# A change to a kernel

A Trainium2 kernel in raw Bass. Each change is traced through the code before it is run; then its result is given, and at the end why.

## The inputs

The reference program's inputs, by name, type and shape:

~~~text
x: float32 [8, 512, 256]
ctx_1024: float32 [8, 512, 256]
L0_attn_w_q: float32 [16, 64, 256]
L0_attn_w_k: float32 [16, 64, 256]
L0_attn_w_v: float32 [16, 64, 256]
L0_attn_w_o: float32 [1024, 256]
L0_xattn_Wq: float32 [256, 256]
L0_xattn_Wk: float32 [256, 256]
L0_xattn_Wv: float32 [256, 256]
L0_ffn_g1: float32 [256]
L0_ffn_g2: float32 [256]
L0_ffn_Wq: float32 [256, 256]
L0_ffn_Wkc: float32 [64, 256]
L0_ffn_Wvc: float32 [64, 256]
L0_ffn_Wo: float32 [256, 256]
L0_ffn_Wr: float32 [8, 256]
L0_ffn_expert_bias: float32 [8]
L0_ffn_sW1: float32 [256, 256]
L0_ffn_sW2: float32 [256, 256]
L0_ffn_sW3: float32 [256, 256]
L0_ffn_eW1: float32 [8, 256, 256]
L0_ffn_eW2: float32 [8, 256, 256]
L0_ffn_eW3: float32 [8, 256, 256]
~~~

## The kernel

This version passes the check below. Parts that the changes do not touch are left out, as marked.

~~~python
from contextlib import ExitStack
import numpy as np
import concourse.bass as bass
from concourse import mybir
F32 = mybir.dt.float32
F16 = mybir.dt.float16
BF16 = mybir.dt.bfloat16
ALU = mybir.AluOpType
ACT = mybir.ActivationFunctionType
AX = mybir.AxisListType
ds = bass.ds
P = 128
T = 512
C = 256
CK = C // P
TT = T // P
WS = 16.0
LN_EPS = 1e-5
NEG = -1e30
class Stage:
    def __init__(self, nc, mem, keep, prefix):
        self.nc, self.mem, self.keep, self.prefix = nc, mem, keep, prefix
        self.ahead = {}
        self.turn = self.sem("turn")
    def sb(self, name, shape, dt):
        return self.mem.enter_context(self.nc.sbuf_tensor(f"{self.prefix}_{name}", shape, dt))
    def ps(self, name):
        return self.mem.enter_context(self.nc.psum_tensor(f"{self.prefix}_{name}", [P, T], F32))
    def sem(self, name, ahead=0):
        s = self.keep.enter_context(self.nc.semaphore(f"{self.prefix}_{name}"))
        self.ahead[s] = ahead
        return s
# ... lines 33 to 36 left out
    def wait(self, eng, s, value, apart=False):
        if isinstance(value, int) and value <= 0:
            return
        eng.wait_ge(s, value + self.ahead.get(s, 0))
        if apart and not isinstance(value, int):
            eng.sem_inc(self.turn, 1)
def split_terms(w_hi, w_lo, x_hi, x_lo):
    return ((w_hi, x_hi), (w_lo, x_hi), (w_hi, x_lo))
class Consts:
    def __init__(self, nc, ctx):
        def sb(name, shape, dt):
            return ctx.enter_context(nc.sbuf_tensor(name, shape, dt))
        self.id32 = sb("id32", [P, P], F32)
        self.id16 = sb("id16", [P, P], F16)
# ... lines 51 to 54 left out
        self.sem = ctx.enter_context(nc.semaphore("consts_ready"))
# ... lines 56 to 64 left out
        eng.affine_select(out=self.mask_qk[:, :], in_=self.mask_qk[:, :], compare_op=ALU.is_ge, fill=NEG,
                          base=0, pattern=[[-1, P]], channel_multiplier=1).then_inc(self.sem, 1)
        eng.affine_select(out=self.mask_kq[:, :], in_=self.mask_kq[:, :], compare_op=ALU.is_ge, fill=NEG,
                          base=0, pattern=[[1, P]], channel_multiplier=-1).then_inc(self.sem, 1)
        eng.memset(self.neg_half[:, :], -0.5).then_inc(self.sem, 1)
class Weights:
    def __init__(self, st, chunks, buffers, width):
# ... lines 72 to 74 left out
        self.hi_done, self.done = st.sem("w_hi"), st.sem("w_split")
# ... lines 76 to 81 left out
    def load(self, eng, i):
        self.st.wait(eng, self.done, i + 1 - self.buffers)
        eng.dma_start(self.staged(i), self.chunks[i][0]).then_inc(self.landed[i % self.buffers], 16)
    def high(self, eng, i):
        _, hi, _, gain = self.chunks[i]
        self.st.wait(eng, self.landed[i % self.buffers], 16 * (i // self.buffers + 1))
        eng.activation(hi, self.staged(i), ACT.Copy, scale=WS if gain is None else gain).then_inc(self.hi_done, 1)
    def low(self, eng, i):
        _, hi, lo, gain = self.chunks[i]
        self.st.wait(eng, self.landed[i % self.buffers], 16 * (i // self.buffers + 1))
        self.st.wait(eng, self.hi_done, i + 1)
        eng.scalar_tensor_tensor(out=lo, in0=self.staged(i), scalar=WS if gain is None else gain, in1=hi,
                                 op0=ALU.mult, op1=ALU.subtract).then_inc(self.done, 1)
    def ready(self, eng, n):
        self.st.wait(eng, self.done, n)
def self_attention(nc, keep, mem, k, x_res, x_dram, wqk_dram, wv_dram, wo_dram, B):
    H, D = 16, 64
    GH = 4
# ... lines 100 to 103 left out
    sb, ps, sem, wait = st.sb, st.ps, st.sem, st.wait
    wqk = [sb(f"wqk_{n}", [P, CK * 2 * F], F16) for n in ("hi", "lo")]
    wv = [sb(f"wv_{n}", [P, CK * F], F16) for n in ("hi", "lo")]
    wo = [sb(f"wo_{n}", [P, F // P * C], F16) for n in ("hi", "lo")]
# ... lines 108 to 115 left out
        for hi, lo, dram in (wqk4, (*wv, wv_dram)):
# ... lines 117 to 126 left out
    xn16 = [sb(f"xn_{n}", [P, TT, C], F16) for n in ("hi", "lo")]
    xT = [sb(f"xT_{n}", [P, CK, T], F16) for n in ("hi", "lo")]
    nat = [sb(f"nat_{n}", [P, 2, T], F16) for n in ("q", "k")]
    QA, QB, KA, KB = (sb(n, [P, 2, 2, 2, T], F16) for n in ("QA", "QB", "KA", "KB"))
    V = sb("V", [P, 2, TT, GH, P], F32)
# ... lines 132 to 137 left out
    YT = [sb(f"YT_{n}", [P, F // P, T], F16) for n in ("hi", "lo")]
    pp = [ps("pp0"), ps("pp1")]
    pm = [ps("pm0"), ps("pm1")]
    pS = [ps("pS0"), ps("pS1")]
    pa = [ps("pa0"), ps("pa1")]
# ... lines 143 to 145 left out
    s_qk, s_hi, s_lo = sem("qk"), sem("hi"), sem("lo")
# ... lines 147 to 164 left out
        kc, at = SLOTS[sl][-1]
        return at + T - P * kc
    def tasks(front, back, wo=None, norm=None):
# ... lines 168 to 182 left out
        for i, (j, sl) in enumerate([(j, sl) for j in range(GH) for sl in range(NS)]):
# ... lines 184 to 203 left out
            if scale is not None:
                bk("SCALE", scale)
                scale = None
            if prev is not None and prev[1] == NS - 1:
                bk("NORM", prev[0])
                scale = prev[0]
# ... lines 210 to 323 left out
    def act_step(eng, name, bg, *a):
# ... lines 325 to 329 left out
        if name == "L4":
            wait(eng, s_xn, TT * (b + 1))
            wait(eng, s_xt, 2 * b)
            eng.activation(xn16[0][:, :, :], xn[:, :, :], ACT.Copy).then_inc(s_xhi, 1)
        if name == "QK":
# ... lines 335 to 339 left out
            eng.activation(nat[qk][:, pair, :], pp[c % 2][:, :], ACT.Copy, scale=1 / WS).then_inc(s_hi, 1)
# ... lines 341 to 347 left out
        if name == "NM":
            wait(eng, s_nt, u + 1)
            wait(eng, s_nd[1 - par], 32 * (2 * b + g // 2 + par))
            eng.activation(NMT[:, :], pm[0][0:16, 0:P], ACT.Copy).then_inc(s_ne, 1)
        if name == "S":
# ... lines 353 to 357 left out
            eng.activation(PR[:, i % 4, 0:n], pS[i % 2][:, 0:n], ACT.Exp, scale=SCALE).then_inc(s_e, 1)
        if name == "NORM":
# ... lines 360 to 365 left out
            eng.activation(RS[outs, :], pa[j % 2][sums, :], ACT.Ln).then_inc(s_ln, 1)
            wait(eng, s_ln, GH * u + j + 1)
            eng.activation(RS[outs, :], RS[outs, :], ACT.Exp, scale=-1.0).then_inc(s_rc, 1)
    def dve_step(eng, name, bg, *a):
# ... lines 370 to 384 left out
        if name == "L3":
            wait(eng, s_rstd, b + 1)
            wait(eng, s_xlo, b)
            for t in range(TT):
                eng.tensor_scalar(xn[:, t, :], x_res[:, ds(b * TT + t, 1), :], mv[:, t, 0:1], rstd[:, t:t + 1],
                                  ALU.subtract, ALU.mult).then_inc(s_xn, 1)
# ... lines 391 to 397 left out
        if name == "QK":
            c, = a
            qk, pair = c // 2, c % 2
            wait(eng, s_hi, 4 * u + c + 1)
            if c == 0:
                wait(eng, s_s, US * (u - 1))
            for side in range(2):
                rows = slice(side * D, (side + 1) * D)
# ... lines 406 to 418 left out
        if name == "SCALE":
# ... lines 420 to 425 left out
            eng.tensor_tensor(Y[outs, pair, :], pa[j % 2][outs, :], RS[outs, :], ALU.mult).then_inc(s_y, 1)
        if name == "WO":
            for h in range(2):
                wait(eng, s_wo, 2 * b + h + 1)
                xr = x_res[:, ds(b * TT + 2 * h, 2), :]
                eng.scalar_tensor_tensor(out=xr, in0=pp[h][:, :].rearrange("p (t c) -> p t c", t=2), scalar=1 / WS,
                                         in1=xr, op0=ALU.mult, op1=ALU.add).then_inc(s_xr, 1)
# ... lines 433 to 436 left out
    def pool_step(eng, name, bg, *a):
# ... lines 438 to 442 left out
        if name == "L4":
            wait(eng, s_xhi, b + 1)
            wait(eng, s_xt, 2 * b)
            eng.tensor_tensor(xn16[1][:, :, :], xn[:, :, :], xn16[0][:, :, :], ALU.subtract).then_inc(s_xlo, 1)
        if name == "SCALE" and a[0] % 2 == 1:
# ... lines 448 to 453 left out
            eng.tensor_tensor(YT[1][:, pr, :], Y[:, pair, :], YT[0][:, pr, :], ALU.subtract).then_inc(s_yl, 1)
    def sp_step(eng, name, bg, *a):
# ... lines 456 to 458 left out
        lo, hi = slice(0, D), slice(D, P)
        if name == "W" and a[0] + weights.buffers < len(chunks):
            weights.load(eng, a[0] + weights.buffers)
        if name == "CP":
            wait(eng, s_hi, 4 * u + 4, apart=True)
            wait(eng, s_s, US * (u - 1), apart=True)
            wait(eng, s_pre, NPRE, apart=True)
            for side, own in ((0, lo), (1, hi)):
                eng.dma_start(QA[lo, par, side, :, :], nat[0][own, :, :]).then_inc(s_cp[par], 16)
                eng.dma_start(QA[hi, par, side, :, :], nat[0][own, :, :]).then_inc(s_cp[par], 16)
                eng.dma_start(KA[own, par, side, :, :], nat[1][own, :, :]).then_inc(s_cp[par], 16)
# ... lines 470 to 505 left out
    with nc.Block() as block:
# ... lines 507 to 523 left out
        def _(eng):
            for t_ in (QB, KB):
                eng.memset(t_[:, :, :, :, :], 0.0).then_inc(s_pz, 1)
            for par in range(2):
                for j in range(GH):
                    ones = V[:, par, :, j, D:P] if j % 2 == 0 else V[:, par, :, j, 0:D]
# ... lines 530 to 541 left out
def cross_attention(nc, keep, mem, k, x_res, ctx_dram, scratch, wq_dram, wk_dram, wv_dram, B):
    H, D = 16, 16
    GH = 4
    NG = H // GH
    NP = H // 2
    SCALE = D ** -0.5 / WS ** 2
    ONE = WS ** 2
    MROW = 3 * D
    st = Stage(nc, mem, keep, "x")
    sb, ps, sem, wait = st.sb, st.ps, st.sem, st.wait
    w_f = {n: [sb(f"w{n}_{m}", [P, CK * C], F16) for m in ("hi", "lo")] for n in "qkv"}
    chunks = [(d, w_f[n][0][:, :], w_f[n][1][:, :], None) for n, d in (("q", wq_dram), ("k", wk_dram), ("v", wv_dram))]
    weights = Weights(st, chunks, len(chunks), CK * C)
    w = {n: [z[:, :].rearrange("p (k m) -> p k m", k=CK) for z in w_f[n]] for n in "qkv"}
# ... lines 556 to 559 left out
    xn = sb("xn", [P, TT, C], F32)
    cx = sb("cx", [P, TT, C], F32)
    xn16 = [sb(f"xn_{n}", [P, TT, C], F16) for n in ("hi", "lo")]
    cx16 = [sb(f"cx_{n}", [P, TT, C], F16) for n in ("hi", "lo")]
    xT = [sb(f"xT_{n}", [P, CK, T], F16) for n in ("hi", "lo")]
    cT = [sb(f"cT_{n}", [P, CK, T], F16) for n in ("hi", "lo")]
    nat = [[sb(f"nat_{n}{m}", [P, CK, T], F16) for m in ("hi", "lo")] for n in "qk"]
    QT = sb("QT", [P, 2, NP, T], F16)
    KT = sb("KT", [P, 2, NP, 2, T], F16)
    zrow = sb("zrow", [1, NP * T], F16)
    orow = sb("orow", [1, NP * T], F16)
    V = sb("V", [P, 2, TT, H, 2 * D], F32)
    NM = sb("NM", [P, GH * TT], F32)
    NMT = sb("NMT", [GH * TT, P], F16)
# ... lines 574 to 577 left out
    pp = [ps("pp0"), ps("pp1")]
    pm = [ps("pm0"), ps("pm1")]
    pS = [ps("pS0"), ps("pS1")]
    pa = ps("pa")
# ... lines 582 to 586 left out
    s_qk, s_hi, s_lo = sem("qk"), sem("hi"), sem("lo")
# ... lines 588 to 601 left out
    NEXT_AT = [{0: [("LX",)], 1: [("L1",)], 3: [("L2",)], 5: [("L3",)], 7: [("L4",)], 10: [("LC",)],
                12: [("XT", 0)], 14: [("XT", 1)]},
               {0: [("CT", 0)], 1: [("CT", 1)], 2: [("QK", 0)], 4: [("QK", 1)], 6: [("QK", 2)], 8: [("QK", 3), ("ST",)],
                10: [("V", 0)], 11: [("V", 1)], 14: [("LD", 0)]},
# ... lines 606 to 633 left out
    def pe_step(eng, name, bg, *a):
# ... lines 635 to 637 left out
        if name in ("XT", "CT"):
            h, = a
            src, hi, lo, done = (xn16, s_xhi, s_xlo, s_xt) if name == "XT" else (cx16, s_chi, s_clo, s_ct)
            wait(eng, (hi, lo)[h], b + 1)
            if name == "XT":
# ... lines 643 to 645 left out
            for kc in range(CK):
                for t in range(TT):
                    o = (kc * TT + t) * P
                    m = eng.transpose(pp[h][:, :].bitcast(F16)[:, o:o + P], src[h][:, t, kc * P:(kc + 1) * P], k.id16[:, :])
            m.then_inc(done, 1)
        if name == "QK":
# ... lines 652 to 658 left out
            for kc in range(CK):
                for ww, x in split_terms(*(z[:, kc, ch * P:(ch + 1) * P] for z in w["qk"[qk]]),
                                         *(z[:, kc, :] for z in (xT, cT)[qk])):
                    m = eng.matmul(pp[ch][:, :], ww, x, start=(n == 0), stop=(n == 5))
                    n += 1
            m.then_inc(s_qk, 1)
        if name == "V":
            h, = a
            wait(eng, s_lo, 4 * b + 3 + h)
            for tt in range(2):
                t = 2 * h + tt
                n = 0
                for kc in range(CK):
                    for ww, x in split_terms(*(z[:, kc, :] for z in w["v"]), *(z[:, kc, t * P:(t + 1) * P] for z in cT)):
                        m = eng.matmul(pp[h][:, tt * C:(tt + 1) * C], x, ww, start=(n == 0), stop=(n == 5))
# ... lines 674 to 698 left out
        if name == "AV":
# ... lines 700 to 704 left out
            for j in range(GH):
                m = eng.matmul(pa[2 * D * j:2 * D * (j + 1), :], V[:, par, kc, GH * g + j, :], PR[:, kc % 2, j, :],
# ... lines 707 to 714 left out
    def act_step(eng, name, bg, *a):
# ... lines 716 to 718 left out
        if name == "LC":
            wait(eng, s_cx, 16 * (b + 1))
            wait(eng, s_ct, 2 * b)
            eng.activation(cx16[0][:, :, :], cx[:, :, :], ACT.Copy).then_inc(s_chi, 1)
        if name == "L4":
            wait(eng, s_xn, TT * (b + 1))
            wait(eng, s_xt, 2 * b)
            eng.activation(xn16[0][:, :, :], xn[:, :, :], ACT.Copy).then_inc(s_xhi, 1)
        if name == "CT":
# ... lines 728 to 731 left out
            eng.activation(cT[h][:, :, :], pp[h][:, :].bitcast(F16).rearrange("p (k t) -> p k t", k=CK), ACT.Copy)\
               .then_inc(s_ce, 1)
        if name == "QK":
# ... lines 735 to 738 left out
            eng.activation(nat[c // 2][0][:, c % 2, :], pp[c % 2][:, :], ACT.Relu).then_inc(s_hi, 1)
        if name == "V":
# ... lines 741 to 743 left out
            eng.activation(V[:, par, 2 * h:2 * h + 2, :, 0:D], pp[h][:, :].rearrange("p (t h d) -> p t h d", t=2, d=D),
                           ACT.Relu, scale=1 / WS).then_inc(s_vo, 1)
        if name == "NM":
            wait(eng, s_nt, u + 1)
            wait(eng, s_nd[1 - g % 2], 32 * (2 * b + g // 2 + g % 2))
            eng.activation(NMT[:, :], pm[0][0:SU, 0:P], ACT.Copy, scale=1 / ONE).then_inc(s_ne, 1)
        if name == "S":
# ... lines 751 to 755 left out
            eng.activation(PR[:, kc % 2, j, :], pS[i % 2][:, :], ACT.Exp, scale=SCALE).then_inc(s_e, 1)
        if name == "NORM":
            wait(eng, s_av, TT * (u + 1))
            wait(eng, s_tr, u)
            eng.activation(YS[:, :], pa[:, :], ACT.Copy).then_inc(s_ys, 1)
    def dve_step(eng, name, bg, *a):
# ... lines 762 to 772 left out
        if name == "L3":
            wait(eng, s_rstd, b + 1)
            wait(eng, s_xlo, b)
            for t in range(TT):
                eng.tensor_scalar(xn[:, t, :], x_res[:, ds(b * TT + t, 1), :], mv[:, t, 0:1], rstd[:, t:t + 1],
                                  ALU.subtract, ALU.mult).then_inc(s_xn, 1)
        if name == "XT":
# ... lines 780 to 783 left out
            eng.tensor_copy(xT[h][:, :, :], pp[h][:, :].bitcast(F16).rearrange("p (k t) -> p k t", k=CK)).then_inc(s_xe, 1)
        if name == "QK":
            c, = a
            wait(eng, s_hi, 4 * b + c + 1)
            eng.scalar_tensor_tensor(out=nat[c // 2][1][:, c % 2, :], in0=pp[c % 2][:, :], scalar=0.0,
                                     in1=nat[c // 2][0][:, c % 2, :], op0=ALU.max, op1=ALU.subtract).then_inc(s_lo, 1)
# ... lines 790 to 797 left out
        if name == "TR":
# ... lines 799 to 803 left out
            eng.tensor_tensor(OT[:, :, :, :], o[:, :, :, 0:D],
                              RC[:, :, :].unsqueeze(3).to_broadcast([P, TT, GH, D]), ALU.mult).then_inc(s_ot, 1)
    def pool_step(eng, name, bg, *a):
        b, par, g, u = idx(bg)
        if name == "LC":
            wait(eng, s_chi, b + 1)
            wait(eng, s_ct, 2 * b)
            eng.tensor_tensor(cx16[1][:, :, :], cx[:, :, :], cx16[0][:, :, :], ALU.subtract).then_inc(s_clo, 1)
# ... lines 812 to 814 left out
        if name == "L4":
            wait(eng, s_xhi, b + 1)
            eng.tensor_tensor(xn16[1][:, :, :], xn[:, :, :], xn16[0][:, :, :], ALU.subtract).then_inc(s_xlo, 1)
        if name == "TR":
            wait(eng, s_ot, u + 1, apart=True)
            xr = x_res[:, ds(b * TT, TT), g * GH * D:(g + 1) * GH * D]
            eng.tensor_tensor(xr, xr, OT[:, :, :, :].rearrange("p t j d -> p t (j d)"), ALU.add).then_inc(s_x, 1)
    def sp_step(eng, name, bg, *a):
# ... lines 823 to 827 left out
        if name == "ST":
            wait(eng, s_hi, 4 * b + 4, apart=True)
# ... lines 830 to 876 left out
    with nc.Block() as block:
# ... lines 878 to 896 left out
        def _(eng):
            eng.memset(zrow[:, :], 0.0).then_inc(s_pre, 1)
            eng.memset(orow[:, :], ONE).then_inc(s_pre, 1)
            eng.memset(V[:, :, :, :, D:2 * D].rearrange("p b t h d -> p (b t h) d"), 1.0).then_inc(s_pre, 1)
# ... lines 901 to 909 left out
def moe_block(nc, keep, mem, k, x_res, out_dram, d, B):
    H, D = 4, 64
    NE = 9
    EF = C // P
    ER = NE - 1
# ... lines 915 to 917 left out
    sb, ps, sem, wait = st.sb, st.ps, st.sem, st.wait
    gg = sb("gains", [P, 2, CK], F32)
    gw = sb("gains_ws", [P, 2, CK], F32)
    bias = sb("bias", [P, ER], F32)
    s_g, s_gw, s_bias = sem("gains"), sem("gains_ws"), sem("bias")
    widths = {"wq": C, "wkv": 3 * D, "wo": C, "wr": ER, "w1": C, "w3": C, "w2": C}
    gain = {"wq": 0, "wkv": 0, "wr": 1, "w1": 1, "w3": 1}
    WIDE = 4 * C
# ... lines 926 to 928 left out
    for n, m in widths.items():
        ne = NE if n in ("w1", "w2", "w3") else 1
        hi, lo = (sb(f"{n}_{q}", [P, CK * ne * m], F16) for q in ("hi", "lo"))
        per = ne * m if n in gain else CK * ne * m
        for c0 in range(0, CK * ne * m, per):
            for o in range(c0, c0 + per, WIDE):
                cols = slice(o, min(o + WIDE, c0 + per))
                chunks.append((d[n][:, cols], hi[:, cols], lo[:, cols],
                               gw[:, gain[n], c0 // per:c0 // per + 1] if n in gain else None))
        ready[n] = len(chunks)
        w[n] = [z[:, :].rearrange("p (k m) -> p k m", k=CK) for z in (hi, lo)]
# ... lines 940 to 945 left out
    X = sb("X", [P, TT, C], F32)
    nx = sb("nx", [P, TT, C], F32)
    n16 = [sb(f"n16_{n}", [P, TT, C], F16) for n in ("hi", "lo")]
    xT = [sb(f"xT_{n}", [P, CK, T], F16) for n in ("hi", "lo")]
    fT = [sb(f"fT_{n}", [P, CK, T], F16) for n in ("hi", "lo")]
    natq = sb("natq", [P, 2, T], F16)
    natk = sb("natk", [P, T], F16)
    QA, QB = (sb(n, [P, 2, 2, T], F16) for n in ("QA", "QB"))
    KA, KB = (sb(n, [P, 2, T], F16) for n in ("KA", "KB"))
    V = sb("V", [P, TT, 2, P], F32)
    NM = sb("NM", [P, H * TT], F32)
    NMT = sb("NMT", [H * TT, P], F16)
    PR = sb("PR", [P, 4, T], F32)
    PA = sb("PA", [P, 2, T], F32)
    RS = sb("RS", [P, T], F32)
    Y = sb("Y", [P, 2, T], F32)
    YT = [sb(f"YT_{n}", [P, 2, T], F16) for n in ("hi", "lo")]
# ... lines 963 to 969 stand in the diff
    M = sb("M", [P, TT], F32)
    R = sb("R", [P, TT], F32)
    M8 = sb("M8", [P, TT, 8], F32)
    I8 = sb("I8", [P, TT, 8], mybir.dt.uint32)
# ... lines 974 to 976 left out
    O1 = sb("O1", [P, TT, ER], F32)
    O2 = sb("O2", [P, TT, ER], F32)
    CB = sb("CB", [P, TT, ER], F32)
    pp = ps("pp")
    pS = [ps("pS0"), ps("pS1")]
# ... lines 982 to 988 stand in the diff
    s_ve = sem("ve")
    s_hi, s_op, s_v = sem("hi"), sem("operands"), sem("v")
    s_mx, s_red, s_nt, s_ne, s_nd = sem("mx"), sem("red", 2), sem("nm_turned"), sem("nm_out"), sem("nm_placed")
    s_s, s_e, s_av, s_rc, s_y = sem("scores"), sem("exp", 2), sem("av", 4), sem("recip"), sem("y", 1)
    s_pa, s_yh, s_yl = sem("pa_out", 1), sem("yhi"), sem("ylo", 1)
    s_x1, s_xr = sem("X1"), sem("xres")
    s_ft = sem("fT")
# ... lines 996 to 1006 stand in the diff
    s_dc = {n: sem(f"dve_{n}") for n in LINKS}
    def attention(b):
        out = [(2, "N1", b), (3, "NP1", b), (2.5, "N2", b), (2.5, "NS", b), (3, "NP2", b), (2.5, "N3", b), (2, "N4", b),
               (5, "XT", b, 0), (3, "XT", b, 1), (3, "QK", b, 0), (3, "QK", b, 1), (3, "QK", b, 2), (3, "V", b)]
# ... lines 1011 to 1021 left out
                if j % 2 == 0 and j and kc == 2:
                    out.append((0, "YS", b, j - 1))
        return out + [(6, "YS", b, H - 1), (4, "WO", b, 0), (2, "WO", b, 1), (1, "F1", b), (3, "NP3", b), (1, "F2", b),
                      (2, "F3", b), (6, "END", b)]
    def experts(b):
# ... lines 1027 to 1038 stand in the diff
            t, out = 0.0, []
            for s in steps:
                t += s[0]
                out.append((t, k, s[1:]))
            return [(u / t, k, s) for u, k, s in out]
# ... lines 1044 to 1073 stand in the diff
            for t in range(TT):
                n = 0
# ... lines 1076 to 1082 stand in the diff
            j, t = a
            i = j * TT + t
            if i == 0:
                wait(eng, s_op, b + 1)
                wait(eng, s_e, 16 * b)
            wait(eng, s_red, 16 * b + i - 1)
            eng.matmul(pS[i % 2][:, :], QA[:, j % 2, j // 2, t * P:(t + 1) * P], KA[:, j % 2, :], start=True,
# ... lines 1090 to 1093 left out
        if name == "S":
# ... lines 1095 to 1100 left out
            eng.matmul(pS[i % 2][:, :], KA[:, j % 2, ks], QA[:, j % 2, j // 2, :], start=True, stop=False)
            eng.matmul(pS[i % 2][:, :], KB[:, j % 2, ks], QB[:, j % 2, j // 2, :], start=False, stop=True)\
               .then_inc(s_s, 1)
        if name == "AV":
            j, kc = a
            wait(eng, s_e, 16 * b + j * TT + kc + 1)
            if kc == 0:
                wait(eng, s_pa, H * b + j)
                wait(eng, s_v, b + 1)
# ... lines 1110 to 1123 stand in the diff
            e, c = a
            n_ = e * EF + c
            if name == "H1" and n_ == 0:
# ... lines 1127 to 1141 stand in the diff
            e, h = a
            wait(eng, s_hlo, NH * b + EF * (e + 1))
            wait(eng, s_acc, 2 * NE * b + 2 * e + h)
            for tt in range(2):
                t = 2 * h + tt
# ... lines 1147 to 1153 stand in the diff
    w2flat = [z.rearrange("p k m -> p (k m)") for z in w["w2"]]
    def act_step(eng, name, b, *a):
        if name == "W":
            weights.high(eng, a[0])
        if name in ("N4", "F3"):
            f = name == "F3"
            wait(eng, s_nx, 2 * b + (2 if f else 1))
            wait(eng, s_pp, NPP * b + (XT + 2 if f else FT + 2 - NPP))
            eng.activation(n16[0][:, :, :], nx[:, :, :], ACT.Copy).then_inc(s_nhi, 1)
# ... lines 1163 to 1174 stand in the diff
        if name == "NM":
            wait(eng, s_nt, b + 1)
            wait(eng, s_nd, 32 * b)
            eng.activation(NMT[:, :], pS[0][0:16, 0:P], ACT.Copy).then_inc(s_ne, 1)
        if name == "S":
# ... lines 1180 to 1183 left out
            eng.activation(PR[:, kc, :], pS[i % 2][:, :], ACT.Exp, scale=SCALE).then_inc(s_e, 1)
        if name == "NORM":
            wait(eng, s_av, 16 * b + TT * (a[0] + 1))
            wait(eng, s_y, H * b + a[0] - 1)
            eng.activation(PA[:, a[0] % 2, :], pa[:, :], ACT.Copy).then_inc(s_pa, 1)
        if name == "YS":
            pair = a[0] // 2
            wait(eng, s_y, H * b + a[0] + 1)
            wait(eng, s_pp, NPP * b + WO + 2 - NPP)
            eng.activation(YT[0][:, pair, :], Y[:, pair, :], ACT.Copy).then_inc(s_yh, 1)
        if name in ("X1", "X2"):
            n = ("X1", "X2").index(name)
            src, dst = ((L[:, :, :], E[:, :, :]), (M[:, :], G[:, :]))[n]
            wait(eng, s_rx, 2 * b + n + 1)
            eng.activation(dst, src, ACT.Exp).then_inc(s_re, 1)
        if name == "H1":
            e, c = a
            n = e * EF + c
            wait(eng, s_h1, NH * b + n + 1)
            wait(eng, s_a, NH * b + n - 1)
            eng.activation(TH[:, c, :], p1[c][:, :], ACT.Tanh, scale=0.5 / WS).then_inc(s_th, 1)
        if name == "H3":
# ... lines 1206 to 1213 stand in the diff
            links[0] += 1
            per, times = LINKS[name]
            ins.then_inc(s_dc[name], 1)
            wait(eng, s_dc[name], per * (times * b + (a[0] if times > 1 else 0)) + links[0], apart=True)
        def stats(src):
            for t in range(TT):
                i = eng.bn_stats(st6[:, t, :], src(t))
            link(i)
            for t in range(TT):
                i = eng.bn_aggr(mv[:, t, :], st6[:, t, :])
            link(i)
# ... lines 1225 to 1229 left out
        if name == "N2":
            wait(eng, s_pow, 3 * b + 1)
            wait(eng, s_xr, b)
            for t in range(TT):
                i = eng.tensor_scalar(X[:, t, :], x_res[:, ds(b * TT + t, 1), :], mv[:, t, 0:1], rr[:, t:t + 1],
                                      ALU.subtract, ALU.mult)
            link(i)
        if name in ("NS", "F1"):
            stats(lambda t: X[:, t, :])
            link(eng.tensor_tensor(m2[:, :], mv[:, :, 0], mv[:, :, 0], ALU.mult))
# ... lines 1240 to 1243 left out
            wait(eng, s_pow, 3 * b + n)
            wait(eng, s_nlo, 2 * b + n - 2)
            for t in range(TT):
                i = eng.tensor_scalar(nx[:, t, :], X[:, t, :], rr[:, t:t + 1], None, ALU.mult)
            i.then_inc(s_nx, 1)
# ... lines 1249 to 1260 stand in the diff
            c, = a
            wait(eng, s_hi, 3 * b + c + 1)
            if c == 0:
                wait(eng, s_s, 16 * b)
# ... lines 1265 to 1274 stand in the diff
            if c == 2:
                for side in range(2):
                    own = slice(side * D, (side + 1) * D)
                    for rows in (slice(0, D), slice(D, P)):
                        eng.tensor_copy(QA[rows, side, :, :], natq[own, :, :])
                    eng.tensor_copy(KA[own, side, :], natk[own, :])
                    i = eng.tensor_copy(KB[own, side, :], natk[own, :])
# ... lines 1282 to 1296 left out
            wait(eng, s_rc, H * b + j + 1)
            if j % 2 == 0:
                wait(eng, s_yl, 2 * b)
            eng.tensor_tensor(Y[outs, j // 2, :], PA[outs, j % 2, :], RS[outs, :], ALU.mult).then_inc(s_y, 1)
        if name == "WO":
# ... lines 1302 to 1308 stand in the diff
        def wide(x):
# ... lines 1310 to 1316 stand in the diff
            link(eng.tensor_reduce(M[:, :], L[:, :, :], AX.X, ALU.max))
            eng.tensor_tensor(L[:, :, :], L[:, :, :], wide(M[:, :]), ALU.subtract).then_inc(s_rx, 1)
        if name == "R1":
            wait(eng, s_re, 2 * b + 1)
            link(eng.tensor_reduce(R[:, :], E[:, :, :], AX.X, ALU.add))
            link(eng.reciprocal(R[:, :], R[:, :]))
            link(eng.tensor_tensor(E[:, :, :], E[:, :, :], wide(R[:, :]), ALU.mult))
        if name == "R2":
            for t in range(TT):
                i = eng.max(M8[:, t, :], E[:, t, :])
            link(i)
            for t in range(TT):
                i = eng.max_index(I8[:, t, :], M8[:, t, :], E[:, t, :])
            link(i)
            link(eng.tensor_copy(IF[:, :, :], I8[:, :, 0:2]))
            eng.tensor_tensor(M[:, :], M8[:, :, 1], M8[:, :, 0], ALU.subtract).then_inc(s_rx, 1)
        if name == "R3":
            wait(eng, s_re, 2 * b + 2)
            link(eng.tensor_scalar(R[:, :], G[:, :], 1.0, WS, ALU.add, ALU.mult))
            link(eng.reciprocal(W2[:, 0, :], R[:, :]))
            link(eng.tensor_tensor(W2[:, 1, :], W2[:, 0, :], G[:, :], ALU.mult))
        if name == "R4":
            for n, o in enumerate((O1, O2)):
                link(eng.tensor_tensor(o[:, :, :], iota[:, :].unsqueeze(1).to_broadcast([P, TT, ER]),
                                       wide(IF[:, :, n]), ALU.is_equal))
                link(eng.tensor_tensor(o[:, :, :], o[:, :, :], wide(W2[:, n, :]), ALU.mult))
            link(eng.tensor_tensor(CB[:, :, :], O1[:, :, :], O2[:, :, :], ALU.add))
        if name == "H1":
            e, c = a
            n = e * EF + c
            wait(eng, s_th, NH * b + n + 1)
            eng.scalar_tensor_tensor(out=A[:, c, :], in0=TH[:, c, :], scalar=1.0, in1=p1[c][:, :], op0=ALU.add,
                                     op1=ALU.mult).then_inc(s_a, 1)
        if name == "H3":
            e, c = a
            n = e * EF + c
            wait(eng, s_a, NH * b + n + 1)
            wait(eng, s_h3, NH * b + n + 1)
            wait(eng, s_hlo, NH * b + n - 1)
            eng.scalar_tensor_tensor(out=HF[:, c, :], in0=p3[:, :], scalar=0.5 / WS ** 2, in1=A[:, c, :], op0=ALU.mult,
                                     op1=ALU.mult).then_inc(s_hh, 1)
        if name == "O":
            e, h = a
            wait(eng, s_o, 2 * NE * b + 2 * e + h + 1)
            if e == 0 and h == 0:
                wait(eng, s_xr, b + 1)
            if e == 0:
                xr = x_res[:, ds(b * TT + 2 * h, 2), :]
                i = eng.scalar_tensor_tensor(out=xr, in0=po[:, :].rearrange("p (t c) -> p t c", t=2), scalar=1 / WS,
                                             in1=xr, op0=ALU.mult, op1=ALU.add)
            else:
                wait(eng, s_acc, 2 * NE * b + 2 * e + h - 1)
                for tt in range(2):
                    t = 2 * h + tt
                    xr = x_res[:, ds(b * TT + t, 1), :]
                    i = eng.scalar_tensor_tensor(out=xr, in0=po[:, tt * C:(tt + 1) * C].unsqueeze(1), scalar=CB[:, t, e - 1:e],
                                                 in1=xr, op0=ALU.mult, op1=ALU.add)
            i.then_inc(s_acc, 1)
    def pool_step(eng, name, b, *a):
# ... lines 1376 to 1378 left out
        if name in ("N4", "F3"):
            wait(eng, s_nhi, 2 * b + (2 if name == "F3" else 1))
            eng.tensor_tensor(n16[1][:, :, :], nx[:, :, :], n16[0][:, :, :], ALU.subtract).then_inc(s_nlo, 1)
        if name == "XR":
            wait(eng, s_x1, 2 * (b + 1), apart=True)
            xr = x_res[:, ds(b * TT, TT), :]
            eng.tensor_tensor(xr, xr, X[:, :, :], ALU.add).then_inc(s_xr, 1)
        if name == "YS":
            pair = a[0] // 2
            wait(eng, s_yh, 2 * b + pair + 1)
            eng.tensor_tensor(YT[1][:, pair, :], Y[:, pair, :], YT[0][:, pair, :], ALU.subtract).then_inc(s_yl, 1)
        if name == "H3":
# ... lines 1391 to 1397 stand in the diff
        if name == "NM":
            wait(eng, s_ne, b + 1, apart=True)
            for side in range(2):
                r = D if side == 0 else 0
                eng.dma_start(QB[r:r + 1, side, :, :].rearrange("o a t -> o (a t)"),
                              NMT[8 * side:8 * side + 8, :]).then_inc(s_nd, 16)
        if name == "OUT":
            wait(eng, s_acc, 2 * NE * (b + 1), apart=True)
            eng.dma_start(out_dram[:, ds(b * TT, TT), :], x_res[:, ds(b * TT, TT), :]).then_inc(s_out, 16)
    def program(eng, step):
# ... lines 1408 to 1413 left out
        run([("READY", 0, len(chunks)), ("FT", 0, 0), ("FT", 0, 1)])
        with eng.Fori(0, B - 1) as b:
            ex = experts(b)
            tail = [s[1:] for s in ex[-3:]]
            run(merge(ex[:-3], attention(b + 1)) + [("FT", b + 1, 0), tail[0], ("FT", b + 1, 1), *tail[1:], ("OUT", b)])
        run([s[1:] for s in experts(B - 1)] + [("OUT", B - 1)])
    with nc.Block() as block:
# ... lines 1421 to 1430 left out
        def _(eng):
            st.start(eng)
            eng.iota(iota[:, :], pattern=[[1, ER]], base=0, channel_multiplier=0,
# ... lines 1434 to 1440 left out
        def _(eng):
            wait(eng, s_g, 32)
            eng.tensor_scalar(gw[:, :, :], gg[:, :, :], WS, None, ALU.mult).then_inc(s_gw, 1)
            wait(eng, s_gw, 1)
            for t_ in (QB[:, :, :, :], KB[:, :, :], KA[:, :, :], QA[:, :, :, :]):
                eng.memset(t_, 0.0).then_inc(s_pz, 1)
            eng.memset(V[:, :, 0, D:P], 1.0).then_inc(s_pre, 1)
            eng.memset(V[:, :, 1, 0:D], 1.0).then_inc(s_pre, 1)
# ... lines 1449 to 1458 left out
def decoder_layer(nc, B, d, out):
    rows = "(n p) c -> p n c"
    scratch = nc.dram_tensor("q_k_parts", [4, C, T], F16, kind="Internal").ap()
    with ExitStack() as keep:
        k = Consts(nc, keep)
        x_res = keep.enter_context(nc.sbuf_tensor("x_res", [P, B * TT, C], F32))
        with ExitStack() as mem:
            self_attention(nc, keep, mem, k, x_res, d["x"].rearrange(rows, p=P), d["a_wqk"], d["a_wv"], d["a_wo"], B)
        with ExitStack() as mem:
            cross_attention(nc, keep, mem, k, x_res, d["ctx"].rearrange(rows, p=P), scratch,
                            d["x_wq"], d["x_wk"], d["x_wv"], B)
        with ExitStack() as mem:
            moe_block(nc, keep, mem, k, x_res, out.rearrange(rows, p=P), d, B)
def kernel(**inputs):
# ... lines 1473 to 1476 left out
    def rows(w):
        c, m = w.shape
        return np.ascontiguousarray(w.reshape(c // P, P, m).transpose(1, 0, 2).reshape(P, -1))
    def heads(w):
        return w.reshape(-1, C).T
# ... lines 1482 to 1484 left out
    data = {
        "x": a["x"].reshape(B * T, C),
        "ctx": a["ctx_1024"].reshape(B * T, C),
        "a_wqk": rows(np.concatenate([heads(a["L0_attn_w_q"]), heads(a["L0_attn_w_k"])], 1)),
        "a_wv": rows(heads(a["L0_attn_w_v"])),
        "a_wo": rows(a["L0_attn_w_o"]),
        "x_wq": rows(a["L0_xattn_Wq"].T), "x_wk": rows(a["L0_xattn_Wk"].T), "x_wv": rows(a["L0_xattn_Wv"].T),
        "g1": np.ascontiguousarray(ffn["g1"].reshape(CK, P).T),
        "g2": np.ascontiguousarray(ffn["g2"].reshape(CK, P).T),
        "bias": ffn["expert_bias"],
        "wq": rows(ffn["Wq"].T),
        "wkv": rows(np.concatenate([ffn["Wkc"], ffn["Wkc"], ffn["Wvc"]]).T),
        "wo": rows(ffn["Wo"].T), "wr": rows(ffn["Wr"].T),
        "w1": rows(experts("W1").reshape(-1, C).T), "w3": rows(experts("W3").reshape(-1, C).T),
        "w2": rows(experts("W2").transpose(0, 2, 1).reshape(-1, C)),
# ... lines 1500 to 1503 left out
    out = nc.dram_tensor("out_x", (B * T, C), F32, kind="ExternalOutput").ap()
    decoder_layer(nc, B, d, out)
    r = run_bass_kernel_spmd(nc, [{f"in_{n}": v for n, v in data.items()}], core_ids=[0])
    return r.results[0]["out_x"].reshape(B, T, C)
~~~

## The check

Each version is built for the chip and then run in the instruction-level simulator with its race detector on. The run must end, and the outputs must be finite and agree with the reference within bounds. A version can fail by a data race, a semaphore race, a deadlock, NaN or inf, wrong values, a read of memory that it has not written, or a refusal by the build. The simulator fills memory that was never written with NaN and refuses most reads of bytes that still belong to an earlier tile. The race detector takes semaphore waits and drains, with what follows from them, as order. Queue order serves between TensorE's matmuls and transposes, except in the row-tile case below; on another engine it does not order a compute instruction's write after an earlier compute instruction's read, whatever the distance. It also counts as data races, when nothing orders them, two engines on one PSUM bank and 32-partition quadrant, reads included; two matmuls from different row tiles of one tiling mode into one bank and quadrant; and two Pool instructions in which different Q7 cores both read or both write the same 16 partitions, the cores being counted from each operand's start partition. A wait on an engine's compute instruction covers its earlier compute instructions. Most reads of SBUF or PSUM bytes last written under another tensor's name are refused, padding included.

## Change 1, to the kernel above

~~~diff
--- before.py
+++ after.py
@@ -963,7 +963,7 @@
     TH = sb("TH", [P, 2, T], F32)
     A = sb("A", [P, EF, T], F32)
     HF = sb("HF", [P, EF, T], F32)
-    H16 = [sb(f"H16_{n}", [P, 2, EF, T], F16) for n in ("hi", "lo")]
+    H16 = [sb(f"H16_{n}", [P, 3, EF, T], F16) for n in ("hi", "lo")]
     iota = sb("iota", [P, ER], F32)
     L = sb("L", [P, TT, ER], F32)
     E = sb("E", [P, TT, ER], F32)
@@ -982,7 +982,6 @@
     pa = ps("pa")
     p1 = [ps("p1_0"), ps("p1_1")]
     p3, po = ps("p3"), ps("po")
-    pp16 = pp[:, :].bitcast(F16)
     s_pre, s_pz = sem("presets"), sem("preset_parts")
     s_pp, s_pf = sem("pp_filled"), sem("pp_free")
     s_pow, s_x, s_nx, s_nhi, s_nlo = sem("pow"), sem("X"), sem("nx"), sem("nhi"), sem("nlo")
@@ -996,11 +995,13 @@
     s_rx, s_re = sem("router_in"), sem("router_exp")
     s_cb = sem("combine")
     s_h1, s_h3, s_th, s_a, s_hh = sem("h1"), sem("h3"), sem("tanh"), sem("a", 2), sem("h", 1)
-    s_hhi, s_hlo, s_o, s_acc = sem("hhi"), sem("hlo", 2), sem("o", 1), sem("acc", 1)
+    s_hhi, s_hlo, s_o, s_acc = sem("hhi"), sem("hlo", 2), sem("o", 5), sem("acc", 1)
     s_out = sem("out")
     NPRE = 9
     XT, QK, VV, WO, FT, RT = 0, 2, 5, 6, 8, 10
     NPP = 11
+    def bank(n):
+        return (pp, pa)[n % 2]
     NH = NE * EF
     LINKS = {"N1": (2, 1), "N2": (1, 1), "NS": (3, 1), "F1": (3, 1), "FT": (1, 2), "QK": (1, 3), "WO": (1, 2),
              "RT": (2, 1), "R1": (3, 1), "R2": (3, 1), "R3": (3, 1), "R4": (5, 1)}
@@ -1027,12 +1028,12 @@
         h = [(1.3, n, b, e, c) for e in range(NE) for c in range(EF) for n in ("H1", "H3")]
         o = [(1.3, "O", b, e, c) for e in range(NE) for c in range(2)]
         r = [[(0, n, b) for n in names] for names in (("X1", "R1"), ("R2",), ("X2", "R3"), ("R4",))]
-        out = [(0.5, "RT", b), (0, "XR", b)] + h[:4] + r[0] + h[4:6] + r[1]
+        out = [(0.5, "RT", b), (0, "XR", b)] + h[:4] + r[0] + h[4:6] + r[1] + h[6:8] + r[2]
         for i in range(len(o)):
             out.append(o[i])
-            out += h[2 * i + 6:2 * i + 8]
-            if i < 2:
-                out += r[2 + i]
+            out += h[2 * i + 8:2 * i + 10]
+            if i == 0:
+                out += r[3]
         return out
     def merge(x, y):
         def at(steps, k):
@@ -1044,30 +1045,33 @@
         return [s for _, _, s in sorted(at(x, 0) + at(y, 1), key=lambda z: z[:2]) if s[0] != "END"]
     def pe_step(eng, name, b, *a):
         def turn(n):
-            wait(eng, s_pf, NPP * b + n)
+            wait(eng, s_pf, NPP * b + (n - 1 if n >= 2 and n != WO else min(n, WO) // 2 * 2))
+            return bank(n)[:, :]
         if name == "READY":
             weights.ready(eng, a[0])
         if name in ("XT", "FT"):
             h, = a
-            turn((XT if name == "XT" else FT) + h)
+            o16 = turn((XT if name == "XT" else FT) + h).bitcast(F16)
             wait(eng, (s_nhi, s_nlo)[h], 2 * b + (1 if name == "XT" else 2))
             for kc in range(CK):
                 for t in range(TT):
                     o = (kc * TT + t) * P
-                    m = eng.transpose(pp16[:, o:o + P], n16[h][:, t, kc * P:(kc + 1) * P], k.id16[:, :])
+                    m = eng.transpose(o16[:, o:o + P], n16[h][:, t, kc * P:(kc + 1) * P], k.id16[:, :])
             m.then_inc(s_pp, 1)
         if name == "QK":
             c, = a
-            turn(QK + c)
+            out = turn(QK + c)
+            if c == 0:
+                wait(eng, s_pf, NPP * b + 2)
             ww = [z[:, :, c * P:(c + 1) * P] for z in w["wq"]] if c < 2 else [z[:, :, 0:P] for z in w["wkv"]]
             n = 0
             for kc in range(CK):
                 for l, r in split_terms(ww[0][:, kc, :], ww[1][:, kc, :], xT[0][:, kc, :], xT[1][:, kc, :]):
-                    m = eng.matmul(pp[:, :], l, r, start=(n == 0), stop=(n == 5))
+                    m = eng.matmul(out, l, r, start=(n == 0), stop=(n == 5))
                     n += 1
             m.then_inc(s_pp, 1)
         if name in ("V", "RT"):
-            turn(VV if name == "V" else RT)
+            out = turn(VV if name == "V" else RT)
             ww = [z[:, :, P:P + D] for z in w["wkv"]] if name == "V" else w["wr"]
             xx = xT if name == "V" else fT
             nw = D if name == "V" else ER
@@ -1076,7 +1080,7 @@
                 for kc in range(CK):
                     for l, r in split_terms(ww[0][:, kc, :], ww[1][:, kc, :],
                                             *(z[:, kc, t * P:(t + 1) * P] for z in xx)):
-                        m = eng.matmul(pp[:, t * nw:(t + 1) * nw], r, l, start=(n == 0), stop=(n == 5))
+                        m = eng.matmul(out[:, t * nw:(t + 1) * nw], r, l, start=(n == 0), stop=(n == 5))
                         n += 1
             m.then_inc(s_pp, 1)
         if name == "MX":
@@ -1110,14 +1114,14 @@
             eng.matmul(pa[:, :], V[:, kc, j % 2, :], PR[:, kc, :], start=(kc == 0), stop=(kc == TT - 1)).then_inc(s_av, 1)
         if name == "WO":
             h, = a
-            turn(WO + h)
+            out = turn(WO + h)
             wait(eng, s_yl, 2 * b + 2)
             for tt in range(2):
                 t = 2 * h + tt
                 n = 0
                 for pr in range(2):
                     for l, r in split_terms(*(z[:, pr, :] for z in w["wo"]), *(z[:, pr, t * P:(t + 1) * P] for z in YT)):
-                        m = eng.matmul(pp[:, tt * C:(tt + 1) * C], r, l, start=(n == 0), stop=(n == 5))
+                        m = eng.matmul(out[:, tt * C:(tt + 1) * C], r, l, start=(n == 0), stop=(n == 5))
                         n += 1
             m.then_inc(s_pp, 1)
         if name in ("H1", "H3"):
@@ -1127,15 +1131,15 @@
                 wait(eng, s_ft, 2 * (b + 1))
             if name == "H1":
                 wait(eng, s_a, NH * b + n_ - 1)
-                bank, wn, done = p1[c], "w1", s_h1
+                out, wn, done = p1[c], "w1", s_h1
             else:
                 wait(eng, s_hh, NH * b + n_)
-                bank, wn, done = p3, "w3", s_h3
+                out, wn, done = p3, "w3", s_h3
             n = 0
             for kc in range(CK):
                 o = e * C + c * P
                 for l, r in split_terms(*(z[:, kc, o:o + P] for z in w[wn]), *(z[:, kc, :] for z in fT)):
-                    m = eng.matmul(bank[:, :], l, r, start=(n == 0), stop=(n == 5))
+                    m = eng.matmul(out[:, :], l, r, start=(n == 0), stop=(n == 5))
                     n += 1
             m.then_inc(done, 1)
         if name == "O":
@@ -1147,7 +1151,7 @@
                 n = 0
                 for c in range(EF):
                     o = (e * EF + c) * C
-                    for l, r in split_terms(*(z[:, o:o + C] for z in w2flat), *(z[:, e % 2, c, t * P:(t + 1) * P] for z in H16)):
+                    for l, r in split_terms(*(z[:, o:o + C] for z in w2flat), *(z[:, e % 3, c, t * P:(t + 1) * P] for z in H16)):
                         m = eng.matmul(po[:, tt * C:(tt + 1) * C], r, l, start=(n == 0), stop=(n == 5))
                         n += 1
             m.then_inc(s_o, 1)
@@ -1163,12 +1167,12 @@
         if name == "QK":
             c, = a
             wait(eng, s_pp, NPP * b + QK + c + 1)
-            eng.activation(natq[:, c, :] if c < 2 else natk[:, :], pp[:, :], ACT.Copy, scale=1 / WS).then_inc(s_hi, 1)
+            eng.activation(natq[:, c, :] if c < 2 else natk[:, :], bank(QK + c)[:, :], ACT.Copy, scale=1 / WS).then_inc(s_hi, 1)
         if name == "V":
             wait(eng, s_pp, NPP * b + VV + 1)
             wait(eng, s_av, 16 * b)
             vv = V[:, :, :, :].rearrange("p t s (e d) -> p t (s e) d", e=2)[:, :, 0:4:3, :]
-            eng.activation(vv, pp[:, 0:TT * D].rearrange("p (t d) -> p t d", t=TT).unsqueeze(2).to_broadcast([P, TT, 2, D]),
+            eng.activation(vv, bank(VV)[:, 0:TT * D].rearrange("p (t d) -> p t d", t=TT).unsqueeze(2).to_broadcast([P, TT, 2, D]),
                            ACT.Copy, scale=1 / WS).then_inc(s_v, 1)
             wait(eng, s_v, b + 1, apart=True)
             eng.sem_inc(s_pf, 1)
@@ -1206,8 +1210,8 @@
             e, c = a
             n = e * EF + c
             wait(eng, s_hh, NH * b + n + 1)
-            wait(eng, s_o, 2 * NE * b + (2 * (e - 1) if e >= 2 else 0))
-            eng.activation(H16[0][:, e % 2, c, :], HF[:, c, :], ACT.Copy).then_inc(s_hhi, 1)
+            wait(eng, s_o, 2 * NE * b + 2 * (e - 2))
+            eng.activation(H16[0][:, e % 3, c, :], HF[:, c, :], ACT.Copy).then_inc(s_hhi, 1)
     def dve_step(eng, name, b, *a):
         links = [0]
         def link(ins):
@@ -1249,12 +1253,12 @@
         if name == "XT":
             h, = a
             wait(eng, s_pp, NPP * b + XT + h + 1)
-            eng.tensor_copy(xT[h][:, :, :], pp16.rearrange("p (k t) -> p k t", k=CK)).then_inc(s_pf, 1)
+            eng.tensor_copy(xT[h][:, :, :], bank(XT + h)[:, :].bitcast(F16).rearrange("p (k t) -> p k t", k=CK)).then_inc(s_pf, 1)
         if name == "FT":
             h, = a
             wait(eng, s_pp, NPP * b + FT + h + 1)
             wait(eng, s_h3, NH * b)
-            link(eng.tensor_copy(fT[h][:, :, :], pp16.rearrange("p (k t) -> p k t", k=CK)))
+            link(eng.tensor_copy(fT[h][:, :, :], bank(FT + h)[:, :].bitcast(F16).rearrange("p (k t) -> p k t", k=CK)))
             eng.sem_inc(s_pf, 1)
             eng.sem_inc(s_ft, 1)
         if name == "QK":
@@ -1265,10 +1269,10 @@
             for side in range(2):
                 rows = slice(side * D, (side + 1) * D)
                 if c < 2:
-                    i = eng.scalar_tensor_tensor(out=QB[rows, side, c, :], in0=pp[rows, :], scalar=1 / WS,
+                    i = eng.scalar_tensor_tensor(out=QB[rows, side, c, :], in0=bank(QK + c)[rows, :], scalar=1 / WS,
                                                  in1=natq[rows, c, :], op0=ALU.mult, op1=ALU.subtract)
                 else:
-                    i = eng.scalar_tensor_tensor(out=KA[rows, 1 - side, :], in0=pp[rows, :], scalar=1 / WS,
+                    i = eng.scalar_tensor_tensor(out=KA[rows, 1 - side, :], in0=bank(QK + c)[rows, :], scalar=1 / WS,
                                                  in1=natk[rows, :], op0=ALU.mult, op1=ALU.subtract)
             link(i)
             eng.sem_inc(s_pf, 1)
@@ -1302,7 +1306,7 @@
             h, = a
             wait(eng, s_pp, NPP * b + WO + h + 1)
             xr = X[:, 2 * h:2 * h + 2, :]
-            link(eng.scalar_tensor_tensor(out=xr, in0=pp[:, :].rearrange("p (t c) -> p t c", t=2), scalar=1 / WS,
+            link(eng.scalar_tensor_tensor(out=xr, in0=bank(WO + h)[:, :].rearrange("p (t c) -> p t c", t=2), scalar=1 / WS,
                                           in1=xr, op0=ALU.mult, op1=ALU.add))
             eng.sem_inc(s_pf, 1)
             eng.sem_inc(s_x1, 1)
@@ -1310,7 +1314,7 @@
             return x.unsqueeze(2).to_broadcast([P, TT, ER])
         if name == "RT":
             wait(eng, s_pp, NPP * b + RT + 1)
-            link(eng.scalar_tensor_tensor(out=L[:, :, :], in0=pp[:, 0:TT * ER].rearrange("p (t e) -> p t e", t=TT),
+            link(eng.scalar_tensor_tensor(out=L[:, :, :], in0=bank(RT)[:, 0:TT * ER].rearrange("p (t e) -> p t e", t=TT),
                                           scalar=1 / WS, in1=bias[:, :].unsqueeze(1).to_broadcast([P, TT, ER]),
                                           op0=ALU.mult, op1=ALU.add))
             eng.sem_inc(s_pf, 1)
@@ -1391,7 +1395,7 @@
             e, c = a
             n = e * EF + c
             wait(eng, s_hhi, NH * b + n + 1)
-            eng.tensor_tensor(H16[1][:, e % 2, c, :], HF[:, c, :], H16[0][:, e % 2, c, :], ALU.subtract).then_inc(s_hlo, 1)
+            eng.tensor_tensor(H16[1][:, e % 3, c, :], HF[:, c, :], H16[0][:, e % 3, c, :], ALU.subtract).then_inc(s_hlo, 1)
     def sp_step(eng, name, b, *a):
         if name == "W" and a[0] + weights.buffers < len(chunks):
             weights.load(eng, a[0] + weights.buffers)
~~~

### Trace

1. Hunks, in order.
 - `H16` grows from 2 to 3 expert slots, hi and lo.
 - `pp16` is removed.
 - The preset of `s_o` goes from 1 to 5, and `bank(n)` alternates `pp` and `pa`.
 - `experts` moves the router steps X2, R3 and R4, and puts `h[6:8]` before the first O.
 - `turn(n)` gets a new threshold on `s_pf` and returns a bank. PE steps XT, FT, QK, V, RT and WO write through it, and QK with c=0 gets an extra wait.
 - In H1/H3 the local name `bank` becomes `out`.
 - O reads slot `e % 3`.
 - ACT QK, V and H3, DVE XT, FT, QK, WO and RT, and Pool H3 follow with the new banks and slots. ACT H3 waits `2 * NE * b + 2 * (e - 2)`.

2. Space. `[P, 3, EF, T]` F16 is 6144 bytes a partition against 4096, so +4096 in all. The block's printed tensors come to about 148 KB, plus staging and `x_res` of 4096·B. B and the number of staging buffers stand in unprinted lines, so no exact total can be formed. PSUM keeps its eight banks: pp, pS0, pS1, pa, p1_0, p1_1, p3, po.

3. H16 reuse. Does expert e overwrite a slot still being read? Its last readers are the two O steps of e-3, which make the count `2(e-3)+2 = 2(e-2)`. For e=3 that is 2 (O(0,0), O(0,1)). For e=0 of batch b it is 18b-4 = 18(b-1)+14, which covers e=6 of the previous batch, the last user of slot 0. For e=1 it is 18(b-1)+16, e=7. Pool writes the lo half only after `s_hhi`, so it is covered too. With b=0 in a register, -4+5 = 1, not negative. Closed by that wait and `sem("o", 5)`.

4. Order of experts. `h[:8]` covers experts 0 and 1. Then O(0,0), `h[8:10]` (e=2), R4, O(0,1), `h[10:12]`, O(1,0), `h[12:14]` (e=3). H3 of e=3 needs `s_o` at 2, and both O steps stand before it. e=4 begins at h[16], after o[4], and needs 4. The first DVE read of `CB` is O(1,0), after R4. X2 follows R2, and R3 waits `s_re`. No cycle appears.

5. Bank map: XT 0,1 → pp,pa; QK 2,3,4 → pp,pa,pp; V 5 → pa; WO 6,7 → pp,pa; FT 8,9 → pp,pa; RT 10 → pp. The next batch's XT 0 is pp again.
 Thresholds of `turn` above 11b: n=0→0, 1→0, 2→1 (then 2), 3→2, 4→3, 5→4, 6→6, 7→6, 8→7, 9→8, 10→9.
 As to bank reuse alone, each wait covers the earlier user: QK1 (pa) needs XT1's free, count 2; V (pa) needs QK1's, count 4; WO0 needs QK2's, 5, and gets 6; FT0 needs 7, FT1 needs 8, RT needs FT0's, 9. XT0 after RT needs 11(b+1), which is its threshold. No bank is refilled early by these users.

6. `pa` is also the AV accumulator. Can AV hit V's bank while ACT drains it? AV with kc=0 has `wait(eng, s_v, b + 1)`, and QK1's free came before V. Can WO1 overwrite the last AV result? WO waits `s_yl, 2 * b + 2`; that follows Y of head 3, which is made from `PA`, copied from `pa` by NORM. XT1 of the next batch waits for all frees of the batch before. These are ordered.

7. `s_pf` now has two incrementers with steps possibly outstanding together: QK2 (DVE) and V (ACT). Could either meet a wait at 5? No wait at 5 exists. V's turn waits 4, all DVE frees in DVE order, and V's ACT increment cannot come before V's matmul. WO waits 6, which needs both. No semaphore race here.

8. The old `turn(n)` demanded every earlier free, so it also protected data, not only the bank. Which readers lost that? QK reads `xT[0]` and `xT[1]`; the extra `wait(eng, s_pf, NPP * b + 2)` restores it. V waits 4, enough. H1 has `wait(eng, s_ft, 2 * (b + 1))`. RT reads `xx = fT` through `split_terms(..., *(z[:, kc, ...] for z in xx))`, so its third product reads `fT[1]`. That tensor is written by the DVE copy of FT h=1, whose free is the 10th. RT's threshold is now 9, where the old code had 10. The V/RT branch, printed whole, has no `s_ft` wait.

9. Is RT covered by another route in the loop? The body ends FT(b+1,0), O(7,1), FT(b+1,1), then the O(8,·) steps. The last three of ex are o[15], o[16], o[17], so the order is FT0, o15, FT1, o16, o17, OUT. PE's o17 waits `s_acc` for 17 accumulations of the batch, including o16's on DVE. DVE runs o16 after FT1, and FT1's `link` waits for its copy. So RT of batch b+1 at the next loop pass, or in the epilogue, is ordered by accident.

10. First batch. The prologue is `run([("READY", 0, len(chunks)), ("FT", 0, 0), ("FT", 0, 1)])`, then the loop with b=0. RT has the smallest merge key among steps with PE work; XT of batch 1 is much later and itself needs RT's free. PE therefore runs FT0 transposes, FT1 transposes (turn 8), then RT with `s_pf >= 9`. No O step lies between.
 Values: FT0's DVE copy brings `s_pf` to 9. FT1's copy waits `s_pp` at 10, which the last FT1 transpose raises. RT passes at 9 and its third matmul reads `fT[1]` while DVE has yet to start, or is in, that copy. `s_pf` 10 or `s_ft` 2 would order the two, and the first PE wait on `s_ft` is in H1, after RT. FT's semaphore `s_pp` goes PE to DVE, the wrong way. The engines are independent and synchronise only by semaphores, as the Trainium skill's architecture overview states.

11. Could FT0's wait at 9 imply FT1's copy? DVE takes FT0 first and increments after its own link; FT1's copy comes later. It does not.

12. Operands: transposes still write F16 through a bitcast of a whole PSUM bank; DVE and ACT read `pa` legally. The renamed `out` no longer shadows `bank`. Nothing is refused there.

13. Weighing. One fault stands: RT of batch 0 reads `fT[1]` on TensorE unordered with the VectorE copy that writes it. It is present on every schedule. On the likely timing the read even comes first, so stale bytes or NaN are the rival symptom, and a refused stale read could be reported instead. The forecast is a data race on `fT[1]` in SBUF.

Verdict before the run: it fails with a data race (chance of passing: 6 in 100).

### Result

The version read memory that it had not written, or went out of bounds.

~~~text
RuntimeError: Attempt to read data for sbuf tensor m_fT_lo (id: 119) accessed memory that's potentially conflicting with
  - a_V (line 26, 
~~~

## Trying a fix

Steps 8 and 10 found it. `m_fT_lo`, id 119, is `fT[1]`, unwritten when RT's third product reads it in batch 0; its bytes were last `a_V`'s. Line 26 is the allocation in `Stage.sb`, and the message is cut after it. RT needs both FT copies.

~~~diff
--- before.py
+++ after.py
@@ -1073,4 +1073,6 @@
         if name in ("V", "RT"):
             out = turn(VV if name == "V" else RT)
+            if name == "RT":
+                wait(eng, s_ft, 2 * (b + 1))
             ww = [z[:, :, P:P + D] for z in w["wkv"]] if name == "V" else w["wr"]
             xx = xT if name == "V" else fT
~~~

`s_ft` reaches 2(b+1) only after FT h=1 passes its link, so both halves of `fT` are written before RT. Both FT steps precede RT on TensorE and VectorE and need nothing from it, so no cycle forms. The next increment follows a later transpose, hence the wait. No space is added. The other lowered thresholds recount as safe; the remaining risk is a hidden fault in the bank sharing or left-out lines. Chance of passing: 87 in 100.

The patched version passed the check.

The pass confirms that the wait on `s_ft` removes the refused read; the patched version was not run on a chip. The patch cures the fault. It gives up RT's lowered threshold: TensorE again stands until the copy of `fT[1]` is done, as before the change, while the other thresholds stay lowered. The printed `turn` users show no second place that needs the same wait.

## Why change 1 failed

The check refuses most reads of bytes last written under another tensor's name. In the passing kernel the RT lines were protected by `wait(eng, s_pf, NPP * b + n)` with n = 10, a count that included FT1's free, so the wait guarded the data as well as the bank.

A chip would be harmed too (not run): the Trainium skill's architecture overview says engines run in parallel and synchronise only by semaphores. The router logits of batch 0 could then use stale bytes.

The trace in hindsight. Steps 8 and 10 reach the real cause. Step 13 goes wrong in ranking the symptom. It writes "On the likely timing the read even comes first" and still forecasts a data race, assuming without a check that the unordered pair is reported before the refused read.

The printed code showed the likely order. VectorE's FT1 copy waits `NPP * b + FT + h + 1` on `s_pp`, which the last FT1 transpose raises. TensorE needs no further signal than `s_pf` 9 before RT, and its third matmul is close behind. With b = 0, `fT[1]` has no earlier writer, so an early read meets bytes that its own name has not written, a refusal that the check lists.

Step 9's recount holds: o17 waits for 17 accumulations, and the 17th, o16, stands behind FT1 on VectorE. That protects only later batches, which have an earlier `fT[1]` in any case. The bank thresholds in step 5 also recount correctly, and the patched version passes with all of them in force; RT's 9 is still in `turn`, but the added wait on `s_ft` asks for more.

To carry over. When a shared bank's semaphore threshold is lowered because the banks now alternate, list every SBUF tensor whose writer or reader the old count also covered, and look for another order before the accesses that depend on it. If a read runs ahead of that tensor's first write, a refused read or NaN can be the report in place of a race.
